# A change to a kernel

A Trainium2 kernel in Tile for eight cores. Each change is traced through the code before it is run; then its result is given, and at the end why.

## The inputs

From the reference program:

~~~python
kernel_name = 'mk_flamingo_gated_d1_seqx_r4_14b053'
~~~

The reference program's inputs, by name, type and shape, before any split over the cores:

~~~text
x: bfloat16 [32, 100, 256]
ctx_1024: bfloat16 [32, 361, 256]
g_xattn: bfloat16 [1]
g_ffn: bfloat16 [1]
L0_xattn_Wq: bfloat16 [256, 256]
L0_xattn_bq: bfloat16 [256]
L0_xattn_Wk: bfloat16 [256, 256]
L0_xattn_bk: bfloat16 [256]
L0_xattn_Wv: bfloat16 [256, 256]
L0_xattn_bv: bfloat16 [256]
L0_xattn_Wo: bfloat16 [256, 256]
L0_xattn_bo: bfloat16 [256]
L0_ffn_gate_weight: bfloat16 [8, 256]
L0_ffn_gate_bias: bfloat16 [8]
L0_ffn_up_weights: bfloat16 [8, 128, 256]
L0_ffn_down_weights: bfloat16 [8, 256, 128]
L0_ffn_shared_up_weight: bfloat16 [512, 256]
L0_ffn_shared_down_weight: bfloat16 [256, 512]
~~~

## The kernel

This version passes the check below.

~~~python
import numpy as np
import ml_dtypes
import concourse.tile as tile
from concourse import bass, mybir
BF = mybir.dt.bfloat16
F32 = mybir.dt.float32
ACT = mybir.ActivationFunctionType
ALU = mybir.AluOpType
AX = mybir.AxisListType
EIGHT = ("core_a", "core_b", "hbm")
GROUPS = [list(range(8))]
NB, SQ, SK, D, H = 4, 100, 361, 256, 16
KT = ((0, 121), (121, 120), (241, 120))
TT = ((0, 96), (96, 96), (192, 96), (288, 112))
def input_shard_spec():
    return {
        "x": (EIGHT, None, None),
        "ctx_1024": (EIGHT, None, None),
        "L0_ffn_up_weights": (EIGHT, None, None),
        "L0_ffn_down_weights": (EIGHT, None, None),
        "L0_ffn_shared_up_weight": (("core_a", "core_b"), "hbm"),
        "L0_ffn_shared_down_weight": ("hbm", ("core_a", "core_b")),
    }
def kernel(tc, ins, outs):
    nc = tc.nc
    out = outs[0].rearrange("b s d -> (b s) d").rearrange("(r t) d -> r t d", r=8)
    x = ins["x"].rearrange("b s d -> (b s) d")
    ctx = ins["ctx_1024"].rearrange("b s d -> (b s) d")
    ident_np = np.eye(128, dtype=np.float32).astype(ml_dtypes.bfloat16)
    p32 = np.arange(128) % 32
    mask_np = np.stack([(p32 < 16) * 0.25, (p32 >= 16) * 0.25], 1).astype(np.float32)
    ident_d = nc.inline_tensor(ident_np, name="ident_c")
    mask_d = nc.inline_tensor(mask_np, name="mask_c")
    with (
        tc.sbuf_pool(name="const", bufs=1) as cp,
        tc.sbuf_pool(name="work", bufs=2) as wp,
        tc.sbuf_pool(name="pp", bufs=3) as ppool,
        tc.psum_pool(name="scp", bufs=4) as scp,
        tc.psum_pool(name="avp", bufs=1) as avp,
        tc.psum_pool(name="gpp", bufs=3) as gpp,
    ):
        def gp(shape, dt=F32):
            return gpp.tile(shape, dt, name="gp", tag="gp")
        xall = cp.tile([128, 4, D], BF, name="xall")
        xq = cp.tile([100, 4, D], BF, name="xq")
        cg = [cp.tile([128, 3, D], BF, name=f"ctx{g}") for g in range(4)]
        wk, wq, wv, wo = (cp.tile([128, 2, D], BF, name=n) for n in ("wk", "wq", "wv", "wo"))
        ident = cp.tile([128, 128], BF, name="ident")
        mask = cp.tile([128, 2], F32, name="mask")
        bqk = cp.tile([128, 4], BF, name="bqk")
        gts = cp.tile([128, 2], BF, name="gts")
        gbias = cp.tile([128, 8], BF, name="gbias")
        wup = cp.tile([128, D], BF, name="wup")
        wdn = cp.tile([128, 2, 128], BF, name="wdn")
        wsu = cp.tile([128, 128], BF, name="wsu")
        wsd = cp.tile([128, 128], BF, name="wsd")
        gw = cp.tile([8, D], BF, name="gw")
        bvp = cp.tile([128, 2], BF, name="bvp")
        bor = cp.tile([1, D], BF, name="bor")
        def ctx_load(eng, g):
            if g < 3:
                eng.dma_start(out=cg[g][:], in_=ctx[g * 384:(g + 1) * 384, :].rearrange("(t p) d -> p t d", p=128))
            else:
                eng.dma_start(out=cg[3][:, 0:2, :], in_=ctx[1152:1408, :].rearrange("(t p) d -> p t d", p=128))
                eng.dma_start(out=cg[3][0:36, 2, :], in_=ctx[1408:1444, :])
        def w_load(eng, t, name):
            eng.dma_start(out=t[:], in_=ins[name].rearrange("(k p) d -> p k d", p=128))
        nc.sync.dma_start(out=xq[:, 0, :], in_=x[0:100, :])
        ctx_load(nc.scalar, 0)
        nc.scalar.preload_act_table_set("natural_log_exp_and_others")
        nc.sync.dma_start(out=ident[:], in_=ident_d[:, :])
        w_load(nc.sync, wk, "L0_xattn_Wk")
        w_load(nc.sync, wq, "L0_xattn_Wq")
        nc.gpsimd.dma_start(out=mask[:], in_=mask_d[:, :])
        nc.sync.dma_start(out=bqk[:, 2:4], in_=ins["L0_xattn_bk"].rearrange("(k p) -> p k", p=128))
        nc.sync.dma_start(out=bqk[:, 0:2], in_=ins["L0_xattn_bq"].rearrange("(k p) -> p k", p=128))
        w_load(nc.sync, wv, "L0_xattn_Wv")
        ctx_load(nc.sync, 1)
        nc.sync.dma_start(out=xq[:, 1:4, :], in_=x[100:400, :].rearrange("(t p) d -> p t d", p=100))
        nc.sync.dma_start(out=wup[:], in_=ins["L0_ffn_up_weights"].rearrange("e i h -> (e i) h"))
        nc.sync.dma_start(out=wdn[:], in_=ins["L0_ffn_down_weights"].rearrange("e (k p) i -> p (e k) i", p=128))
        nc.sync.dma_start(out=wsu[:], in_=ins["L0_ffn_shared_up_weight"][:, :])
        nc.sync.dma_start(out=wsd[:], in_=ins["L0_ffn_shared_down_weight"][:, :])
        ctx_load(nc.sync, 2)
        ctx_load(nc.sync, 3)
        for u in range(2):
            for c in range(2):
                r0 = c * 128 + u * 64
                nc.sync.dma_start(out=wo[c * 64:c * 64 + 64, u, :], in_=ins["L0_xattn_Wo"][r0:r0 + 64, :])
                nc.gpsimd.dma_start(out=bvp[c * 64:c * 64 + 64, u:u + 1], in_=ins["L0_xattn_bv"][r0:r0 + 64][:, None])
        nc.sync.dma_start(out=xall[:96, 0:3, :], in_=x[0:288, :].rearrange("(t p) d -> p t d", p=96))
        nc.sync.dma_start(out=xall[:112, 3, :], in_=x[288:400, :])
        nc.gpsimd.dma_start(out=bor[:], in_=ins["L0_xattn_bo"][None, :])
        nc.gpsimd.dma_start(out=gts[:, 0:1], in_=ins["g_xattn"][None, :].to_broadcast([128, 1]))
        nc.gpsimd.dma_start(out=gts[:, 1:2], in_=ins["g_ffn"][None, :].to_broadcast([128, 1]))
        nc.gpsimd.dma_start(out=gbias[:], in_=ins["L0_ffn_gate_bias"][None, :].to_broadcast([128, 8]))
        nc.gpsimd.dma_start(out=gw[:], in_=ins["L0_ffn_gate_weight"][:, :])
        ones = cp.tile([128, 2, 32], BF, name="ones")
        nc.vector.memset(ones[:], 0.0)
        nc.vector.memset(ones[:, 0, 0:16], 1.0)
        nc.vector.memset(ones[:, 1, 16:32], 1.0)
        onerow = cp.tile([1, 128], BF, name="onerow")
        nc.vector.memset(onerow[:], 1.0)
        vz = cp.tile([128, 12, 8, 64], BF, name="vz")
        vzu = vz[:].rearrange("p a h e -> p (a h e)").bitcast(mybir.dt.uint32)
        for j in range(4):
            nc.gpsimd.memset(vzu[:, j * 768:(j + 1) * 768], 0)
        epst = cp.tile([128, 1], F32, name="epst")
        nc.vector.memset(epst[:], 1e-5)
        sent = cp.tile([128, 4, 32], F32, name="sent")
        nc.gpsimd.memset(sent[:], 3.0e38)
        sfp = cp.tile([128, 4, 2, 8], F32, name="sfp")
        nc.gpsimd.memset(sfp[:], -3.0e38)
        def layernorm(src, n, dst):
            st = wp.tile([128, 6], F32, name="st", bufs=4)
            mv = wp.tile([128, 2], F32, name="mv", bufs=4)
            rs = wp.tile([128, 1], F32, name="rs", bufs=4)
            nc.vector.bn_stats(out=st[:n], in_=src)
            nc.vector.bn_aggr(out=mv[:n], in_=st[:n])
            nc.scalar.activation(rs[:n], mv[:n, 1:2], ACT.Ln, bias=epst[:n])
            nc.scalar.activation(rs[:n], rs[:n], ACT.Exp, scale=-0.5)
            nc.vector.tensor_scalar(out=dst, in0=src, scalar1=mv[:n, 0:1], scalar2=rs[:n], op0=ALU.subtract, op1=ALU.mult)
        tg = cp.tile([128, 2], F32, name="tg")
        xnT = cp.tile([128, 2, 400], BF, name="xnT")
        xns = [cp.tile([128, D], BF, name=f"xn{i}") for i in range(4)]
        qb = cp.tile([128, 2, 2, 400], BF, name="qb")
        def ln1_t(i):
            ps = gp([128, 2, 128], BF)
            for k in range(2):
                nc.tensor.transpose(ps[:, k, 0:100], xns[i][:100, k * 128:(k + 1) * 128], ident[:100, :100])
            nc.vector.tensor_copy(xnT[:, :, i * 100:i * 100 + 100], ps[:, :, 0:100])
        def qproj(lo, hi):
            for c in range(2):
                ps = gp([128, hi - lo])
                for k in range(2):
                    nc.tensor.matmul(ps[:], wq[:, k, c * 128:(c + 1) * 128], xnT[:, k, lo:hi], start=k == 0, stop=k == 1)
                nc.vector.scalar_tensor_tensor(
                    out=qb[:, c, :, lo:hi], in0=ps[:].unsqueeze(1).to_broadcast([128, 2, hi - lo]), scalar=bqk[:, c:c + 1],
                    in1=mask[:].unsqueeze(2).to_broadcast([128, 2, hi - lo]), op0=ALU.add, op1=ALU.mult)
        ctxT = cp.tile([128, 2, 1444], BF, name="ctxT")
        def ctx_group0():
            for k in range(2):
                ps = gp([128, 384], BF)
                for t in range(3):
                    nc.tensor.transpose(ps[:, t * 128:(t + 1) * 128], cg[0][:, t, k * 128:(k + 1) * 128], ident[:])
                if k == 0:
                    nc.vector.tensor_copy(ctxT[:, k, 0:384], ps[:])
                else:
                    nc.scalar.copy(ctxT[:, k, 0:384], ps[:])
        def ctx_group(g):
            w = 384 if g < 3 else 292
            ps = gp([128, 2, 384], BF)
            for t in range(3):
                n = min(128, w - t * 128)
                for k in range(2):
                    nc.tensor.transpose(ps[:, k, t * 128:t * 128 + n], cg[g][:n, t, k * 128:(k + 1) * 128], ident[:n, :n])
            nc.vector.tensor_copy(ctxT[:, :, g * 384:g * 384 + w], ps[:, :, 0:w])
        kT = cp.tile([128, 2, 1444], BF, name="kT")
        def kproj(b, c):
            if True:
                ps = gp([128, SK])
                for k in range(2):
                    nc.tensor.matmul(ps[:], wk[:, k, c * 128:(c + 1) * 128], ctxT[:, k, b * SK:(b + 1) * SK], start=k == 0, stop=k == 1)
                if c == 0 or b == 0:
                    nc.scalar.activation(kT[:, c, b * SK:(b + 1) * SK], ps[:], ACT.Identity, bias=bqk[:, 2 + c:3 + c])
                else:
                    nc.vector.tensor_scalar(out=kT[:, c, b * SK:(b + 1) * SK], in0=ps[:], scalar1=bqk[:, 2 + c:3 + c], scalar2=None, op0=ALU.add)
        def vproj(b, js):
            if True:
                ps = gp([128, len(js), D])
                for jj, j in enumerate(js):
                    k0, kn = KT[j]
                    for k in range(2):
                        nc.tensor.matmul(ps[:kn, jj, :], ctxT[:, k, b * SK + k0:b * SK + k0 + kn], wv[:, k, :], start=k == 0, stop=k == 1)
                kn = KT[js[0]][1]
                src = ps[:kn].rearrange("p j (h a d) -> p (j h) a d", h=8, a=2)
                dst = vz[:kn, b * 3 + js[0]:b * 3 + js[0] + len(js)].rearrange("p j h e -> p (j h) e")
                base = dst[:, :, 0:16]
                dst4 = bass.AP(tensor=base.tensor, offset=base.offset, ap=[base.ap[0], base.ap[1], [48, 2], base.ap[2]])
                nc.vector.tensor_copy(dst4, src)
        attnT = cp.tile([128, 2, 400], BF, name="attnT")
        live = {}
        def scores(m):
            b, j = m // 3, m % 3
            k0, kn = KT[j]
            scs = [scp.tile([128, 512], F32, name="sc") for _ in range(4)]
            p = ppool.tile([128, 4, 400], BF, name="p")
            for c in range(2):
                for i in range(4):
                    r = 32 * i
                    nc.tensor.matmul(
                        scs[i][:kn, c * 200:(c + 1) * 200],
                        kT[r:r + 32, c, b * SK + k0:b * SK + k0 + kn],
                        qb[r:r + 32, c, :, b * SQ:(b + 1) * SQ],
                        start=True, stop=True)
            for i in range(4):
                nc.scalar.activation(p[:kn, i], scs[i][:kn, 0:400], ACT.Exp)
            live[m] = p
        def avstep(m):
            b, j = m // 3, m % 3
            kn = KT[j][1]
            p = live.pop(m)
            if j == 0:
                live["av"] = avp.tile([128, 512], F32, name="av")
            av = live["av"]
            for u in range(2):
                for z in range(2):
                    for ab in range(2):
                        for c in range(2):
                            for i in range(2):
                                q = 32 * (2 * c + i)
                                o = av[q:q + 32, z * 256 + u * 100:z * 256 + u * 100 + 100]
                                w = vz[:kn, b * 3 + j, c * 4 + 2 * u + i, ab * 32:ab * 32 + 32] if z == 0 else ones[:kn, ab, :]
                                nc.tensor.matmul(o, w, p[:kn, 2 * u + i, c * 200 + ab * 100:c * 200 + ab * 100 + 100],
                                                 start=(j == 0 and u == 0 and z == 0 and ab == 0),
                                                 stop=(j == 2 and ab == 1), skip_group_check=True)
            if j == 2:
                lz = wp.tile([128, 200], F32, name="lz")
                rz = wp.tile([128, 200], F32, name="rz")
                nc.scalar.activation(lz[:], av[:, 256:456], ACT.Ln)
                nc.scalar.activation(rz[:], lz[:], ACT.Exp, scale=-1.0)
                nc.vector.tensor_tensor(out=attnT[:, :, b * SQ:(b + 1) * SQ], in0=av[:, 0:200].rearrange("p (u q) -> p u q", u=2),
                                        in1=rz[:].rearrange("p (u q) -> p u q", u=2), op=ALU.mult)
        fmine = cp.tile([128, 768], BF, name="fmine")
        fall = cp.tile([128, 8, 768], BF, name="fall")
        gT = cp.tile([128, 2, 8], BF, name="gT")
        bias = cp.tile([128, D], F32, name="bias")
        xb = cp.tile([128, 4, D], F32, name="xb")
        def ffn_weights():
            ps = gp([128, 768], BF)
            for k in range(2):
                nc.tensor.transpose(ps[:, k * 128:(k + 1) * 128], wup[:, k * 128:(k + 1) * 128], ident[:])
                nc.tensor.transpose(ps[:, 384 + k * 128:384 + (k + 1) * 128], wdn[:, k, :], ident[:])
            nc.tensor.transpose(ps[:, 256:384], wsu[:], ident[:])
            nc.tensor.transpose(ps[:, 640:768], wsd[:], ident[:])
            nc.vector.tensor_copy(fmine[:], ps[:])
            with tc.collective(replica_groups=GROUPS, shared_outs=[fall[:]], sems=1) as cc:
                inc = cc.remote_dma_broadcast_einops(fall[:], fmine[:], remote_sem=cc.sems[0], repeat="R p f -> S p R f")
                cc.wait_inc(cc.sems[0], 16, acquire=[fall[:]])
        def ffn_consts():
            ps = gp([128, 2, 8], BF)
            for k in range(2):
                nc.tensor.transpose(ps[:, k, :], gw[:, k * 128:(k + 1) * 128], ident[:8, :8])
            nc.vector.tensor_copy(gT[:], ps[:])
            bvb = cp.tile([128, 2, 128], BF, name="bvb")
            nc.vector.tensor_copy(bvb[:], bvp[:].unsqueeze(2).to_broadcast([128, 2, 128]))
            ps = gp([128, D])
            for u in range(2):
                nc.tensor.matmul(ps[:], bvb[:, u, :], wo[:, u, :], start=u == 0, stop=False)
            nc.tensor.matmul(ps[:], onerow[:], bor[:], start=False, stop=True)
            nc.vector.tensor_scalar(out=bias[:], in0=ps[:], scalar1=tg[:, 0:1], scalar2=None, op0=ALU.mult)
            for i, (t0, n) in enumerate(TT):
                nc.gpsimd.tensor_tensor(out=xb[:n, i, :], in0=xall[:n, i, :], in1=bias[:n], op=ALU.add)
        mine = cp.tile([128, 4, D], BF, name="mine")
        def ffn(i):
            t0, n = TT[i]
            ps = gp([128, D])
            for u in range(2):
                nc.tensor.matmul(ps[:n], attnT[:, u, t0:t0 + n], wo[:, u, :], start=u == 0, stop=u == 1)
            x1 = wp.tile([128, D], F32, name="x1", bufs=4)
            nc.vector.scalar_tensor_tensor(out=x1[:n], in0=ps[:n], scalar=tg[:n, 0:1], in1=xb[:n, i, :], op0=ALU.mult, op1=ALU.add)
            xn = wp.tile([128, D], BF, name="xn2")
            layernorm(x1[:n], n, xn[:n])
            yield
            ps = gp([128, 2, 128], BF)
            for k in range(2):
                nc.tensor.transpose(ps[:, k, 0:n], xn[:n, k * 128:(k + 1) * 128], ident[:n, :n])
            xT = wp.tile([128, 2, 128], BF, name="xT")
            nc.vector.tensor_copy(xT[:, :, 0:n], ps[:, :, 0:n])
            yield
            lg = gp([128, 8])
            for k in range(2):
                nc.tensor.matmul(lg[:n], xT[:, k, 0:n], gT[:, k, :], start=k == 0, stop=k == 1)
            sc = wp.tile([128, 8], F32, name="rsc")
            nc.scalar.activation(sc[:n], lg[:n], ACT.Exp, scale=-1.0)
            nc.vector.tensor_scalar(out=sc[:n], in0=sc[:n], scalar1=1.0, scalar2=None, op0=ALU.add)
            nc.vector.reciprocal(sc[:n], sc[:n])
            sf = sfp[:, i]
            nc.vector.tensor_tensor(out=sf[:n, :, 0:4], in0=sc[:n].rearrange("p (g e) -> p g e", g=2), in1=gbias[:n].rearrange("p (g e) -> p g e", g=2), op=ALU.add)
            t8 = wp.tile([128, 2, 8], F32, name="t8")
            for g in range(2):
                nc.vector.max(out=t8[:n, g, :], in_=sf[:n, g, :])
            gs = wp.tile([128, 2], F32, name="gs")
            nc.vector.tensor_tensor(out=gs[:n], in0=t8[:n, :, 0], in1=t8[:n, :, 1], op=ALU.add)
            mk = wp.tile([128, 8], F32, name="mk")
            for g in range(2):
                nc.vector.scalar_tensor_tensor(out=mk[:n, g * 4:g * 4 + 4], in0=gs[:n, 0:1].to_broadcast([n, 4]), scalar=gs[:n, 1:2],
                                               in1=sf[:n, g, 0:4], op0=ALU.is_ge if g == 0 else ALU.is_lt, op1=ALU.mult)
            m8 = sent[:, i]
            nc.vector.max(out=m8[:n, 0:8], in_=mk[:n])
            rp = wp.tile([128, 8], F32, name="rp")
            nc.vector.match_replace(out=rp[:n], in_to_replace=m8[:n].rearrange("p (a b) -> p a b", b=8)[:, :, 0:2], in_values=mk[:n], imm_value=-3.0e38)
            w8 = wp.tile([128, 8], F32, name="w8")
            ws = wp.tile([128, 1], F32, name="ws")
            nc.vector.scalar_tensor_tensor(out=w8[:n], in0=rp[:n], scalar=-3.0e38, in1=sc[:n], op0=ALU.is_equal, op1=ALU.mult, accum_out=ws[:n])
            nc.vector.tensor_scalar(out=ws[:n], in0=ws[:n], scalar1=1e-20, scalar2=0.4, op0=ALU.add, op1=ALU.mult)
            nc.vector.reciprocal(ws[:n], ws[:n])
            cw = wp.tile([128, 8], BF, name="cw")
            nc.vector.tensor_scalar(out=cw[:n], in0=w8[:n], scalar1=ws[:n], scalar2=None, op0=ALU.mult)
            rs = []
            for g in range(3):
                ps = gp([128, 4, 128])
                for e in range(4):
                    for k in range(2):
                        lw = fall[:, g * 4 + e, k * 128:(k + 1) * 128] if g < 2 else fall[:, 2 * e + k, 256:384]
                        nc.tensor.matmul(ps[:, e, 0:n], lw, xT[:, k, 0:n], start=k == 0, stop=k == 1)
                r = wp.tile([128, 4, 128], BF, name="r", bufs=6)
                nc.scalar.activation(r[:, :, 0:n], ps[:, :, 0:n], ACT.Relu)
                rr = wp.tile([128, 4, 128], BF, name="rr", bufs=6)
                eng = nc.vector if i == 3 else nc.gpsimd
                eng.tensor_tensor(out=rr[:, :, 0:n], in0=r[:, :, 0:n], in1=r[:, :, 0:n], op=ALU.mult)
                rs.append(rr)
                yield
            r2 = []
            for g in range(2):
                pc = gp([128, 4, 128])
                for e in range(4):
                    nc.tensor.matmul(pc[:, e, 0:n], cw[:n, g * 4 + e:g * 4 + e + 1].to_broadcast([n, 128]), ident[:n, :n], start=True, stop=True)
                t = wp.tile([128, 4, 128], BF, name="r2", bufs=4)
                nc.vector.tensor_tensor(out=t[:, :, 0:n], in0=rs[g][:, :, 0:n], in1=pc[:, :, 0:n], op=ALU.mult)
                r2.append(t)
            r2.append(rs[2])
            yield
            ps = gp([128, D])
            for gi, g in enumerate((2, 0, 1)):
                if gi == 1:
                    yield
                for e in range(4):
                    rw_ = fall[:, g * 4 + e, 384:640] if g < 2 else fall[:, 2 * e:2 * e + 2, 640:768]
                    nc.tensor.matmul(ps[:n], r2[g][:, e, 0:n], rw_, start=(gi == 0 and e == 0), stop=(gi == 2 and e == 3))
            nc.vector.scalar_tensor_tensor(out=mine[:n, i, :], in0=ps[:n], scalar=tg[:n, 1:2], in1=x1[:n], op0=ALU.mult, op1=ALU.add)
            yield
        gens = [ffn(i) for i in range(4)]
        F = lambda i: lambda: next(gens[i])
        C = lambda g: lambda: ctx_group(g)
        K = lambda b: lambda: (kproj(b, 0), kproj(b, 1))
        V = lambda b: lambda: (vproj(b, (0,)), vproj(b, (1, 2)))
        T = lambda i: lambda: ln1_t(i)
        W = lambda w: lambda: dmf(w)
        plan = [
            [K(1), ffn_weights, T(1), T(2), T(3)],
            [V(1), lambda: qproj(100, 400)],
            [C(2), W(512), ffn_consts],
            [K(2), W(512), F(0)],
            [V(2), W(256), F(0)],
            [F(0), C(3), F(0), F(0)],
            [K(3), F(1), F(0)],
            [V(3), F(0), F(1), F(0)],
            [F(1), F(1), F(1)],
            [W(512), F(2), F(1)],
            [F(1), F(2), F(1)],
            [F(2), F(2), F(2)],
            [F(3), W(1536), W(1024), F(3), W(256), F(3), F(2), F(3), F(3), F(2), F(2), W(1024), F(3), F(3), F(3)],
        ]
        with tc.manual_schedule(engines={mybir.EngineType.PE, mybir.EngineType.Activation, mybir.EngineType.DVE}):
            warm = cp.tile([128, 512], BF, name="warm")
            nc.vector.memset(warm[:], 0.0)
            wps = avp.tile([128, 512], F32, name="av")
            def dm(k, w=512):
                for _ in range(k):
                    nc.tensor.matmul(wps[:, 0:w], warm[:, 0:128], warm[:, 0:w], start=True, stop=True)
            dm(6)
            layernorm(xq[:, 0, :], 100, xns[0][:100])
            ctx_group0()
            ln1_t(0)
            dm(1)
            kproj(0, 0)
            kproj(0, 1)
            qproj(0, 100)
            dm(2)
            scores(0)
            vproj(0, (0,))
            vproj(0, (1, 2))
            ctx_group(1)
        with tc.manual_schedule(engines={mybir.EngineType.PE}):
            def dmf(w):
                ps = gp([128, 512])
                while w > 0:
                    k = min(w, 512)
                    nc.tensor.matmul(ps[:, 0:k], warm[:, 0:128], warm[:, 0:k], start=True, stop=True)
                    w -= k
            for i in range(1, 4):
                layernorm(xq[:, i, :], 100, xns[i][:100])
            nc.scalar.activation(tg[:], gts[:], ACT.Exp, scale=2.0)
            nc.vector.tensor_scalar(out=tg[:], in0=tg[:], scalar1=1.0, scalar2=None, op0=ALU.add)
            nc.vector.reciprocal(tg[:], tg[:])
            nc.vector.tensor_scalar(out=tg[:], in0=tg[:], scalar1=-2.0, scalar2=1.0, op0=ALU.mult, op1=ALU.add)
            for m in range(12):
                if m < 11:
                    scores(m + 1)
                avstep(m)
                for f in plan[m]:
                    f()
            for f in plan[12]:
                f()
        every = [cp.tile([128, 8, D], BF, name=f"every{i}") for i in range(4)]
        with tc.collective(replica_groups=GROUPS, shared_outs=[e[:] for e in every], sems=4) as cc:
            for i, (t0, n) in enumerate(TT):
                cc.remote_dma_broadcast_einops(every[i][:n], mine[:n, i, :], remote_sem=cc.sems[i], repeat="R p f -> S p R f")
            for i, (t0, n) in enumerate(TT):
                cc.wait_inc(cc.sems[i], 16, acquire=[every[i][:n]])
        for i, (t0, n) in enumerate(TT):
            nc.sync.dma_start(out=out[:, t0:t0 + n, :].rearrange("r p d -> p r d"), in_=every[i][:n])
~~~

## The check

Each version is built for the chip and then run in the instruction-level simulator with its race detector on. The run must end, and the outputs must be finite and agree with the reference within bounds. A version can fail by a data race, a semaphore race, a deadlock, NaN or inf, wrong values, a read of memory that it has not written, or a refusal by the build. The simulator fills memory that was never written with NaN and refuses most reads of bytes that still belong to an earlier tile. Tile gives a tile its slot at its first write; tiles of one tag take their slots in the order in which the code first writes them, while other ready work may be reordered; a deadlock over slots is found when the kernel is built.

## Change 1, to the kernel above

~~~diff
--- before.py
+++ after.py
@@ -105,6 +105,10 @@
         vzu = vz[:].rearrange("p a h e -> p (a h e)").bitcast(mybir.dt.uint32)
         for j in range(4):
             nc.gpsimd.memset(vzu[:, j * 768:(j + 1) * 768], 0)
+        lim = cp.tile([128, 1], F32, name="lim")
+        nc.gpsimd.memset(lim[:], 40.0)
+        one32 = cp.tile([128, 1], F32, name="one32")
+        nc.gpsimd.memset(one32[:], 1.0)
         epst = cp.tile([128, 1], F32, name="epst")
         nc.vector.memset(epst[:], 1e-5)
         sent = cp.tile([128, 4, 32], F32, name="sent")
@@ -219,8 +223,51 @@
                 rz = wp.tile([128, 200], F32, name="rz")
                 nc.scalar.activation(lz[:], av[:, 256:456], ACT.Ln)
                 nc.scalar.activation(rz[:], lz[:], ACT.Exp, scale=-1.0)
+                okm = wp.tile([128, 200], BF, name="okm")
+                cnt = wp.tile([128, 1], F32, name="cnt")
+                nc.vector.scalar_tensor_tensor(out=okm[:], in0=lz[:], scalar=0.0, in1=lim[:].to_broadcast([128, 200]),
+                                               op0=ALU.abs_max, op1=ALU.is_le, accum_out=cnt[:])
+                live["cnt"] = cnt
                 nc.vector.tensor_tensor(out=attnT[:, :, b * SQ:(b + 1) * SQ], in0=av[:, 0:200].rearrange("p (u q) -> p u q", u=2),
                                         in1=rz[:].rearrange("p (u q) -> p u q", u=2), op=ALU.mult)
+        def flag(b):
+            ps = gp([1, 1])
+            nc.tensor.matmul(ps[:], live.pop("cnt")[:], one32[:], start=True, stop=True)
+            fi = wp.tile([1, 1], mybir.dt.int32, name="fi")
+            nc.vector.tensor_copy(fi[:], ps[:])
+            live["fi"] = fi
+        def guard(b):
+            ok = nc.values_load(live.pop("fi")[:], engines=[mybir.EngineType.PE, mybir.EngineType.Activation, mybir.EngineType.DVE],
+                                min_val=0, max_val=25600)
+            with tc.If(ok < 30000):
+                exact_attention(b)
+        def exact_attention(b):
+            av = avp.tile([128, 512], F32, name="av")
+            qs = slice(b * SQ, (b + 1) * SQ)
+            for c in range(2):
+                for r4 in range(4):
+                    for ab in range(2):
+                        u, i = r4 // 2, r4 % 2
+                        r, q = 32 * r4, 32 * (2 * c + i)
+                        ps = gp([128, SK])
+                        nc.tensor.matmul(ps[:SQ], qb[r:r + 32, c, ab, qs], kT[r:r + 32, c, b * SK:(b + 1) * SK], start=True, stop=True)
+                        nm = wp.tile([SQ, 2], F32, name="nm")
+                        nc.vector.tensor_reduce(out=nm[:, 0:1], in_=ps[:SQ], axis=AX.X, op=ALU.max, negate=True)
+                        pe_ = wp.tile([SQ, SK], BF, name="pex")
+                        nc.scalar.activation(pe_[:], ps[:SQ], ACT.Exp, bias=nm[:, 0:1], accum_out=nm[:, 1:2])
+                        nc.vector.reciprocal(nm[:, 1:2], nm[:, 1:2])
+                        nc.vector.tensor_scalar(out=pe_[:], in0=pe_[:], scalar1=nm[:, 1:2], scalar2=None, op0=ALU.mult)
+                        pt = gp([128, 3, SQ], BF)
+                        pts = wp.tile([128, 3, SQ], BF, name="pts")
+                        for j, (k0, kn) in enumerate(KT):
+                            nc.tensor.transpose(pt[:kn, j, :], pe_[:, k0:k0 + kn], ident[:SQ, :SQ])
+                        nc.vector.tensor_copy(pts[:121, 0, :], pt[:121, 0, :])
+                        nc.vector.tensor_copy(pts[:120, 1:3, :], pt[:120, 1:3, :])
+                        for j, (k0, kn) in enumerate(KT):
+                            nc.tensor.matmul(av[q:q + 32, u * 100:u * 100 + 100], vz[:kn, b * 3 + j, c * 4 + r4, ab * 32:ab * 32 + 32],
+                                             pts[:kn, j, :], start=(u == 0 and ab == 0 and j == 0), stop=(ab == 1 and j == 2),
+                                             skip_group_check=True)
+            nc.vector.tensor_copy(attnT[:, :, qs], av[:, 0:200].rearrange("p (u q) -> p u q", u=2))
         fmine = cp.tile([128, 768], BF, name="fmine")
         fall = cp.tile([128, 8, 768], BF, name="fall")
         gT = cp.tile([128, 2, 8], BF, name="gT")
@@ -337,20 +384,22 @@
         V = lambda b: lambda: (vproj(b, (0,)), vproj(b, (1, 2)))
         T = lambda i: lambda: ln1_t(i)
         W = lambda w: lambda: dmf(w)
+        X = lambda b: lambda: flag(b)
+        G = lambda b: lambda: guard(b)
         plan = [
             [K(1), ffn_weights, T(1), T(2), T(3)],
             [V(1), lambda: qproj(100, 400)],
             [C(2), W(512), ffn_consts],
-            [K(2), W(512), F(0)],
+            [X(0), K(2), W(512), G(0), F(0)],
             [V(2), W(256), F(0)],
             [F(0), C(3), F(0), F(0)],
-            [K(3), F(1), F(0)],
+            [X(1), K(3), G(1), F(1), F(0)],
             [V(3), F(0), F(1), F(0)],
             [F(1), F(1), F(1)],
-            [W(512), F(2), F(1)],
+            [X(2), W(1024), G(2), F(2), F(1)],
             [F(1), F(2), F(1)],
             [F(2), F(2), F(2)],
-            [F(3), W(1536), W(1024), F(3), W(256), F(3), F(2), F(3), F(3), F(2), F(2), W(1024), F(3), F(3), F(3)],
+            [X(3), G(3), F(3), W(1536), W(1024), F(3), W(256), F(3), F(2), F(3), F(3), F(2), F(2), W(1024), F(3), F(3), F(3)],
         ]
         with tc.manual_schedule(engines={mybir.EngineType.PE, mybir.EngineType.Activation, mybir.EngineType.DVE}):
             warm = cp.tile([128, 512], BF, name="warm")
~~~

### Trace

1. The hunks, in order.
 - Constants: `lim` and `one32`, each [128, 1] F32 from `cp`, filled by `nc.gpsimd.memset`.
 - `avstep`, `j == 2` branch: new `okm` (BF [128, 200]) and `cnt` (F32 [128, 1]) from `wp`; reads `lz` and `lim`; stores `live["cnt"]`.
 - `flag(b)`: a `gp([1, 1])` PSUM tile, a matmul of `cnt` with `one32`, and an int32 `fi` tile.
 - `guard(b)`: `values_load` of `fi` onto PE, Activation and DVE, then `tc.If(ok < 30000)`.
 - `exact_attention(b)`: a new `avp.tile([128, 512], F32, name="av")`, two `gp` tiles per trip over 16 trips, `wp` tiles `nm`, `pex`, `pts`, and a rewrite of `attnT[:, :, qs]`.
 - `plan`: X and G entries in slots 3, 6, 9 and 12; one `W(512)` in slot 9 becomes `W(1024)`.

2. Constants. `lim[:]` and `one32[:]` are each written whole by one memset before any reader in the code. They hold 8 bytes of data per partition, in SBUF, which GpSimd can write. Tile orders the DVE reader of `lim` and the PE reader of `one32` behind them. Closed.

3. The count. `lz` holds 128 x 200 values from `nc.scalar.activation(lz[:], av[:, 256:456], ACT.Ln)`. The new instruction takes |lz|, compares it with 40.0, and sums along the free dimension into `cnt`, at most 200 per partition. Both inputs are in SBUF and start at partition 0, so the quadrant hazard of two SBUF inputs does not arise. In `flag`, `cnt` [128, 1] as stationary and `one32` [128, 1] as moving give one value, at most 25600, which fp32 holds exactly. `tensor_copy` moves it from PSUM to SBUF as int32 on VectorE, which may read PSUM. The bytes of `cnt` are written under that name before `live.pop("cnt")`: for b=0 in `avstep(2)`, popped in plan[3]. Closed.

4. Which way does the branch go? `max_val=25600` and the test is `ok < 30000`. Every admissible count is below 30000, so the body runs on all four batches, healthy counts included. Does that alone make the values wrong? The body recomputes softmax attention with a row maximum subtracted, then overwrites `attnT` for that batch, so the result could still agree. The condition itself is no failure, though it means the block's code decides the run.

5. Matmul shapes in the body. Trip c=0, r4=0, ab=0: `qb[0:32, 0, 0, 0:100]` against `kT[0:32, 0, 0:361]` gives `ps[:100]` of 361 fp32 columns, 1444 bytes, inside one 2 KiB bank. Exp is applied row-wise with bias `nm[:, 0:1]`, and the sum lands in `nm[:, 1:2]`; both columns are written before being read. The three transposes write 121, 120 and 120 partitions of `pt`. The copies read exactly `pt[:121, 0]` and `pt[:120, 1:3]`, so no unwritten row is touched. The middle trip c=0, r4=3, ab=1 has u=1, i=1, q=32. The last, c=1, r4=3, ab=1, has q=96. No shape exceeds its tile.

6. Accumulation bits in the body's `av`. `start=(u == 0 and ab == 0 and j == 0)` fires for r4=0 (quadrant 2c) and r4=1 (quadrant 2c+1), once each. The PSUM page of the Trainium skill says `first_mm` clears the bits over the bank on the written quadrants. For u=1 the columns 100 to 199 then find clear bits and overwrite. Nothing restarts a quadrant midway. The two `ab` halves add, because `vz` is zero in the other 16 columns. That arithmetic holds.

7. Slots of `avp`. The pool is `tc.psum_pool(name="avp", bufs=1)`, and the body's tile carries the same name "av" as the tile of `avstep`, so both share one slot. Could both be live at once? The loop runs `scores(m + 1)`, then `avstep(m)`, then plan[m].
 - m=0, 1, 2: `av` of batch 0 is written at m=0; its last readers are the Ln and the `attnT` multiply of `avstep(2)`.
 - m=3: `avstep(3)` has b=1, j=0, so it executes `live["av"] = avp.tile(...)` and its matmuls write batch 1's `av`. The slot is taken by batch 1.
 - Only afterwards does plan[3] run: X(0), K(2), W(512), G(0). G(0) calls `exact_attention(0)`, whose `av` is first written by its PV matmul and needs that slot.

8. When does batch 1's `av` leave the slot? It is accumulated in `avstep(4)` and `avstep(5)`, and read by the Ln and the multiply in `avstep(5)`. Those PE instructions come after plan[3] in the code. The region is under `tc.manual_schedule(engines={mybir.EngineType.PE})`, so PE keeps the written order: the body's matmuls must precede `avstep(4)`. Hence the body waits for the release of batch 1's `av`, the release waits for `avstep(5)`, and `avstep(5)` waits behind the body on PE. The first writes of tag "av" also fall in code order, batch 1 before the body. Nothing breaks this circle.

9. Could a second bank or another tag rescue it? The pools take scp 4, avp 1 and gpp 3, in total 8 banks of 8 per partition. Each `av` is 512 fp32, a full 2 KiB bank, so no share of a bank remains. Putting the work inside `tc.If` does not free the outer tile, since its later accessors still exist.

10. The other guards. Plan[6] comes after `avstep(6)` (b=2, j=0) and plan[9] after `avstep(9)` (b=3, j=0): the same circle twice more. Plan[12] comes after `avstep(11)`, when no later `av` exists, so G(3) alone would obtain the slot.

11. `gp` slots around the block. At plan[3] every earlier `gp` tile has its readers issued before G(0): K(2) is evacuated by Activation and DVE, and `dmf` has no reader. Each trip of the body writes two `gp` tiles, `ps` and `pt`, and the pool has three slots. No trouble there. The change of W(1024) merely loops twice over one tile.

12. Weighing. Operands, shapes and bits of the new block hold as traced; the collision over the single `av` slot is met on every schedule that keeps PE in order, at the first guard, while the kernel is built. A refusal of some operand, or of the branch under manual scheduling, is only a possibility that no printed line supports. The forecast is a deadlock over slots.

Verdict before the run: it deadlocks (chance of passing: 4 in 100).

### Result

The version deadlocked.

~~~text
concourse.bass_interp.DeadlockException: Deadlock detected!
Tile av_632 (needed by I-631, BassTileConditionalBlock from kernel.py::242) is waiting for a slot of tag 'av' (without tag= or offset=, a tile's tag is its name) of pool 'avp' (bufs=1); all of that tag's slots are held by av_572.
If the tiles on a line above must be live at the same time, raise bufs= for their tag or give some of them another tag.
Core 0, ins I-923, InstMatmult from kernel.py::306 deadlocked waiting for instruction I-921, InstTensorCopy from kernel.py::270 to complete in instruction I-923
Core 0, ins I-923, InstMatmult from kernel.py::306 deadlocked waiting for instruction I-631, BassTileConditionalBlock from kernel.py::242 to start in instruction I-923
Core 0, ins I-923, InstMatmult from kernel.py::306 deadlocked waiting for instruction I-913, InstMatmult from kernel.py::263 to start in instruction I-923
Core 0, ins I-924, InstMatmult from kernel.py::306 deadlocked waiting for instruction I-921, InstTensorCopy from kernel.py::270 to complete in instruction I-924
Core 0, ins I-924, InstMatmult from kernel.py::306 deadlocked waiting for instruction I-923, InstMatmult from kernel.py::306 to start in instruction I-924
Core 0, ins I-924, InstMatmult from kernel.py::306 deadlocked waiting for instruction I-913, InstMatmult from kernel.py::263 to start in instruction I-924
Core 0, ins I-926, InstTensorScalarPtr from kernel.py::308 deadlocked waiting for instruction I-924, InstMatmult from kernel.py::306 to complete in instruction I-926
Core 0, ins I-926, InstTensorScalarPtr from kernel.py::308 deadlocked waiting for instruction I-913, InstMatmult from kernel.py::263 to start in instruction I-926
Core 0, ins I-931, InstBNStats from kernel.py::122 deadlocked waiting for instruction I-926, InstTensorScalarPtr from kernel.py::308 to complete in instruction I-931
Core 0, ins I-932, InstBNStatsAggregate from kernel.py::123 deadlocked waiting for instruction I-931
~~~

## Trying a fix

Steps 7 and 8 found it: `av_632`, needed by block I-631, is the body's tile of G(0); `av_572`, holding the one slot, is batch 1's. G(0), G(1) and G(2) must precede avsteps 3, 6 and 9, so `plan` moves them with their X entries.

~~~diff
--- before.py
+++ after.py
@@ -390,12 +390,12 @@
             [K(1), ffn_weights, T(1), T(2), T(3)],
             [V(1), lambda: qproj(100, 400)],
-            [C(2), W(512), ffn_consts],
-            [X(0), K(2), W(512), G(0), F(0)],
+            [X(0), C(2), W(512), ffn_consts, G(0)],
+            [K(2), W(512), F(0)],
             [V(2), W(256), F(0)],
-            [F(0), C(3), F(0), F(0)],
-            [X(1), K(3), G(1), F(1), F(0)],
+            [X(1), F(0), C(3), F(0), F(0), G(1)],
+            [K(3), F(1), F(0)],
             [V(3), F(0), F(1), F(0)],
-            [F(1), F(1), F(1)],
-            [X(2), W(1024), G(2), F(2), F(1)],
+            [X(2), F(1), F(1), F(1), G(2)],
+            [W(1024), F(2), F(1)],
             [F(1), F(2), F(1)],
             [F(2), F(2), F(2)],
~~~

Each block now follows the last read of its own batch's `av` and precedes the next batch's first write, so the tag passes through the one slot in order. No generator holds a `gp` tile at a guard, and each `attnT` part is rewritten before its `ffn` reader. No pool grows. The first deadlock may have hidden a fault in the always-taken branch, its register load or its `gp` turnover; that is the main risk. Chance of passing: 77 in 100.

The patched version stopped with an error in the simulator.

~~~text
concourse.bass_interp.WorkerFailure: Worker process crashed during simulation: 1 (exit code 1), 2 (exit code 1), 3 (exit code 1), 4 (exit code 1), 5 (exit code 1), 6 (exit code 1), 7 (exit code 1), 8 (exit code 1)
Worker 1 raised NotImplementedError: DVE TensorScalarPtr wait:S[Pool_88]>=5 out=[dt.bfloat16@okm_526_set:[[200, 128], [1, 200]], dt.float32@cnt_527_set:[[1, 128], [1, 1]]] in=[dt.float32@lz_522_set:[[200, 128], [1, 200]], 0, dt.float32@lim_179_set:[[1, 128], [0, 200]]] op0=AluOpType.abs_max reverse0=False op1=AluOpType.is_le reverse1=False apply_transpose=False is_tensor_scalar_addr=False is_scalar_tensor_tensor=True is_tensor_tensor_scan=False negate_second_output=False  update:S[DVE_88]++1 layer=timed_kernel: abs_max has no VectorE implementation on trn2 (neuron-cc rejects it); use GpSimd
(The other workers' errors are in this exception's `raised`, and on stderr.)
~~~

### A second try, on top of the first

The slot deadlock is gone: the patched version got through scheduling and now stops in simulation on a fault the first one hid. Worker 1 names DVE TensorScalarPtr, output `okm_526_set` with accumulator `cnt_527_set`, inputs `lz_522_set` and `lim_179_set`, `op0` abs_max: VectorE on trn2 has no such operation. That is the added `nc.vector.scalar_tensor_tensor` in `avstep`, which step 3 of the trace accepted. The count needs |lz| <= 40, and lz * lz <= 1600 is the same test up to rounding at the edge. A repair has to supply it from operations VectorE has. GpSimd, which the message offers, would also have to give the accumulator sum, which no printed line shows there. The compare goes first and a multiply by one second, the form of the passing `w8` line. No other printed line uses `abs_max`.

~~~diff
--- before.py
+++ after.py
@@ -107,5 +107,5 @@
             nc.gpsimd.memset(vzu[:, j * 768:(j + 1) * 768], 0)
         lim = cp.tile([128, 1], F32, name="lim")
-        nc.gpsimd.memset(lim[:], 40.0)
+        nc.gpsimd.memset(lim[:], 1600.0)
         one32 = cp.tile([128, 1], F32, name="one32")
         nc.gpsimd.memset(one32[:], 1.0)
@@ -226,6 +226,8 @@
                 okm = wp.tile([128, 200], BF, name="okm")
                 cnt = wp.tile([128, 1], F32, name="cnt")
-                nc.vector.scalar_tensor_tensor(out=okm[:], in0=lz[:], scalar=0.0, in1=lim[:].to_broadcast([128, 200]),
-                                               op0=ALU.abs_max, op1=ALU.is_le, accum_out=cnt[:])
+                lsq = wp.tile([128, 200], F32, name="lsq")
+                nc.vector.tensor_tensor(out=lsq[:], in0=lz[:], in1=lz[:], op=ALU.mult)
+                nc.vector.scalar_tensor_tensor(out=okm[:], in0=lsq[:], scalar=lim[:], in1=one32[:].to_broadcast([128, 200]),
+                                               op0=ALU.is_le, op1=ALU.mult, accum_out=cnt[:])
                 live["cnt"] = cnt
                 nc.vector.tensor_tensor(out=attnT[:, :, b * SQ:(b + 1) * SQ], in0=av[:, 0:200].rearrange("p (u q) -> p u q", u=2),
~~~

VectorE now gets a multiply, a compare and a multiply with an accumulator sum; `cnt` stays at most 200 per partition and the total at most 25600. `lsq` adds 2 x 800 bytes per partition and is written whole before its read. All SBUF inputs start at partition 0. What remains untried is the rest of the new code: the register load, the always-taken block, its negated maximum and its accumulation. Those weigh more than the compare. Chance of passing: 77 in 100.

The patched version passed the check.

The run confirms both patches together for the check; the patched version was not run on a chip. It cures both faults. It does not test the count: every count from 0 to 25600 takes the branch, so a pass shows that the new compare runs, not that its limit of 1600 is right. The first try's "must precede avsteps 3, 6 and 9" is too strong: step 11 leaves a third `gp` slot, so a `gp` tile for the body's `av` is another place to mend. Given up is the order that change 1 chose for three guards: K(2), K(3) and `W(1024)` no longer stand between X and G, and other entries of `plan` stand there now.

## Why change 1 failed

The deadlock rests on the stated rule that first writes of one tag keep code order, and on PE being held to written order: a conditional block cannot wait for a slot whose release stands behind it. Before the change, each batch's `av` had its last read in the code before the next batch's first write, so one slot was enough.

The second rule comes from the simulator's message: `abs_max` has no VectorE implementation on trn2, and the build for the chip rejects it. Before the change no VectorE line used it. The patched version still runs the body on every batch, since `ok < 30000` stands.

On a chip. The build stops while the instructions are being ordered, so no program exists and nothing reaches a chip.

The trace in hindsight. Steps 7 and 8 decided the first result, and they hold. Step 9 asks whether another tag could rescue the body and answers only that no bank is left, though step 11 counts the body's two `gp` tiles against three slots. Step 3 closed the count after looking at partitions, ranges and memories, but not at whether VectorE has the operation. Step 12 repeats that the operands hold and calls a refusal of one a possibility without support; the first try's run showed a refusal of the count's operation. Its other doubt, the branch under manual scheduling, is settled: the patched version keeps `tc.If` and passes. Step 10's later circles, at plan[6] and plan[9], were not shown by a message of their own; the patched `plan` moves those guards too.

To carry over. When a change adds a tile under an existing tag, see whether the tiles of that tag already written hold all its `bufs` slots and whether each still has an accessor that must come after the new tile's writer, for instance on an engine held to written order. With bufs=1 a single such tile is enough. A conditional block that writes the new tile waits as a unit for a slot that is not released. Check also that the engine named has each ALU operation the change gives it: a deadlock at build time can hide a missing one.
